# A change to a kernel

A Trainium2 kernel in raw Bass. Each change is traced through the code before it is run; then its result is given, and at the end why.

## The inputs

From the reference program:

~~~python
kernel_name = 'mk_xattn_ffn_d4_seqx_r8_7ae67a'
~~~

The reference program's inputs, by name, type and shape:

~~~text
x: float32 [8, 256, 128]
ctx_1024: float32 [8, 256, 128]
fside_BxSxS2_0: float32 [8, 256, 256]
mask_BxSxS2_bk0: bool [8, 256, 256]
mask_Bx1xSxS2_ik1: int32 [8, 1, 256, 256]
mask_Bx1xSxS2_if1: int32 [8, 1, 256, 256]
L0_xattn_position_bias: float32 [16, 256, 256]
L0_xattn_Wq: float32 [1024, 128]
L0_xattn_Wk: float32 [1024, 128]
L0_xattn_Wv: float32 [1024, 128]
L0_xattn_Wo: float32 [128, 1024]
L0_ffn_keys: float32 [16, 128]
L0_ffn_w1: float32 [16, 512, 128]
L0_ffn_b1: float32 [16, 512]
L0_ffn_w2: float32 [16, 128, 512]
L0_ffn_b2: float32 [16, 128]
L0_ffn_rw: float32 [16, 128]
L0_ffn_rb: float32 [16]
L1_xattn_Wq: float32 [128, 128]
L1_xattn_bq: float32 [128]
L1_xattn_Wk: float32 [128, 128]
L1_xattn_bk: float32 [128]
L1_xattn_Wv: float32 [128, 128]
L1_xattn_bv: float32 [128]
L1_xattn_Wo: float32 [128, 128]
L1_xattn_bo: float32 [128]
L1_ffn_gate_w: float32 [8, 128]
L1_ffn_lb_bias: float32 [8]
L1_ffn_expert_gate_w: float32 [8, 64, 128]
L1_ffn_expert_up_w: float32 [8, 64, 128]
L1_ffn_expert_down_w: float32 [8, 128, 64]
L1_ffn_shared_gate_w: float32 [128, 128]
L1_ffn_shared_up_w: float32 [128, 128]
L1_ffn_shared_down_w: float32 [128, 128]
L2_ffn_gate_w: float32 [16, 128]
L2_ffn_w1: float32 [16, 64, 128]
L2_ffn_w2: float32 [16, 128, 64]
L2_ffn_sfc1: float32 [256, 128]
L2_ffn_sfc2: float32 [256, 128]
L2_ffn_sfc3: float32 [128, 256]
L3_xattn_Wq: float32 [128, 128]
L3_xattn_bq: float32 [128]
L3_xattn_Wk: float32 [128, 128]
L3_xattn_bk: float32 [128]
L3_xattn_Wv: float32 [128, 128]
L3_xattn_bv: float32 [128]
L3_xattn_Wo: float32 [128, 128]
L3_xattn_bo: float32 [128]
L3_ffn_fast_b: float32 [16, 16]
L3_ffn_w_fc: float32 [512, 128]
L3_ffn_w_proj: float32 [128, 512]
L3_ffn_u: float32 [512, 16]
L3_ffn_v: float32 [16, 128]
L3_ffn_gate: float32 []
~~~

## The kernel

This version passes the check below. Parts that the changes do not touch are left out, as marked.

~~~python
from collections import namedtuple
from contextlib import ExitStack
from itertools import product
import numpy as np
import concourse.bass as bass
from concourse import mybir
F32 = mybir.dt.float32
F16 = mybir.dt.float16
BF16 = mybir.dt.bfloat16
I32 = mybir.dt.int32
U32 = mybir.dt.uint32
U8 = mybir.dt.uint8
ALU = mybir.AluOpType
ACT = mybir.ActivationFunctionType
AX = mybir.AxisListType
P = 128
B = 8
S = 256
SB = S // P
D = 128
TILES = B * SB
CHUNK = 512
CT = CHUNK // P
CHUNKS = B * S // CHUNK
H = 16
HG = 4
# ... lines 27 to 31 left out
E1, I1 = 8, 64
E2, I2 = 16, 64
# ... lines 34 to 42 left out
    base = (np.arange(0, DH, 2) + 0.4 * DH) / (1.4 * DH)
    scale = base[None, :] ** (pos / 512.0)[:, None]
# ... lines 45 to 48 left out
    turn = []
# ... lines 50 to 55 left out
    turn = np.stack(turn).reshape(4, SB, P, D).transpose(2, 0, 1, 3)
# ... lines 57 to 62 left out
    expert = (np.arange(EMAX)[:, None, None] == 2 * np.arange(EMAX // 2)[None, :, None] + p[None, None, :] // 64)
# ... lines 64 to 66 left out
    at = np.broadcast_to(np.arange(EMAX, dtype=float), (P, EMAX))
# ... lines 68 to 73 left out
    def __init__(self, eng, sem):
        self.eng, self.sem, self.base, self.n = eng, sem, 0, 0
    def step(self, ins):
        ins.then_inc(self.sem, 1)
        self.n += 1
        return self
    def settle(self):
        self.eng.wait_ge(self.sem, self.base + self.n)
    def turn(self, i, per, first=0):
        self.start, self.per = self.base + self.n, per
        self.base, self.n = i * per + (self.start - first * per), 0
    def turned(self, turns):
        assert self.n == self.per, (self.n, self.per)
        self.base, self.n = self.start + turns * self.per, 0
def wait(eng, sem, value):
    if isinstance(value, int) and value <= 0:
        return
    eng.wait_ge(sem, value)
# ... lines 92 to 94 left out
def build(nc, io, out, upto=99):
    ctx = ExitStack()
    with ctx:
        def sem(name):
            return ctx.enter_context(nc.semaphore(name))
        psum = ctx.enter_context(nc.psum_tensor("bank", [P, 8 * 512], F32))
        bank = [psum[:, k * 512:(k + 1) * 512] for k in range(8)]
        width = 53100
        sbuf = ctx.enter_context(nc.sbuf_tensor("sbuf", [P, width], F32))
        top = [0]
        def take(shape, dt=F32):
# ... lines 106 to 113 left out
            if len(shape) == 3:
                flat = flat.rearrange("p (a b c) -> p a b c", b=shape[1], c=shape[2])
            return flat
        x = take([TILES, D])
        xn_t = take([B * S])
        eye = take([P])
        eye16 = take([P], BF16)
        ones = take([P])
        drop = take([2 * HG, P], BF16)
# ... lines 123 to 128 stand in the diff
        var = take([TILES])
        rstd = take([TILES])
        xn_part = [take([SB, D]) for _ in range(2)]
        near = {name: take(shape) for name, shape in (("keys_t", [EMAX]), ("rw_t", [EMAX]), ("rb", [EMAX]), ("b2", [D]), ("at", [EMAX]))}
        g0, g0b, key2 = (take([EMAX]) for _ in range(3))
        phases = top[0]
        top[0] = 36800
        far = {}
# ... lines 137 to 151 left out
        far_in = sem("far_in")
# ... lines 153 to 158 left out
        FAR_LOADS = len(far)
        x_done = sem("x_done")
        x_steps = [0]
        programs = {"sync": [], "gpsimd": [], "scalar": [], "vector": [], "tensor": []}
        dve_chain = sem("dve_chain")
        chains = {}
        def dve(eng):
            if "v" not in chains:
                chains["v"] = Chain(eng, dve_chain)
            return chains["v"]
# ... lines 169 to 184 left out
        nrm_xn = sem("nrm_xn")
        nrm_turned = sem("nrm_turned")
        nrm_xt = sem("nrm_xt")
        g_const = sem("g_const")
        g_psum = sem("g_psum")
        g_val = sem("g_val")
        g_exp = sem("g_exp")
        g_ready = sem("g_ready")
        g_turned = sem("g_turned")
        g_t = sem("g_t")
        norms = [0]
        count = {"const": 0, "psum": 0, "val": 0, "exp": 0, "ready": 0, "turned": 0}
        top[0] = phases
        gates = take([TILES, EMAX])
        small_gates = take([TILES, EMAX])
        gates_t = take([B * S])
        logits = take([TILES, EMAX])
        top8 = take([TILES, 8])
        index = take([TILES, 8], U32)
        indexf = take([TILES, 8])
        wk = take([TILES, 8])
        wsum = take([TILES])
        wrec = take([TILES])
        hit = take([TILES, EMAX])
        hitw = take([TILES, EMAX])
        assert top[0] <= phases + 4096
        chosen = take([TILES, EMAX])
        sums = take([2 * E1])
        wmean = take([4])
        expert1 = take([E1 // 2, P])
        xn = take([TILES, D])
        body = top[0]
        class Norm:
            def __init__(self, turned=True, whole=False):
                self.base = B * norms[0]
                norms[0] += 1
                self.whole = whole
                self.tbase = B * turns[0]
                turns[0] += turned
            def ready(self, k):
                return self.tbase + k + 1
# ... lines 226 to 237 left out
            def power(self, g, a, b):
                at = slice(SB * a, SB * b)
                g.wait_ge(nrm_dve, self.base + b)
                g.tensor_tensor(rstd[:, at], var[:, at], half[:, at], ALU.pow).then_inc(nrm_rstd, b - a)
# ... lines 242 to 261 left out
            def turn(self, pe, a, b, to):
                pe.wait_ge(nrm_xn, self.base + b)
                for k in range(a, b):
                    for j in range(SB):
                        at = ((k - a) * SB + j) * P
                        last = pe.transpose(to[:, at:at + P], self.tile(k)[:, j, :], eye)
                last.then_inc(nrm_turned, b - a)
            def copy(self, act, a, b, src):
                act.wait_ge(nrm_turned, self.tbase + b)
                act.activation(xn_t[:, a * S:b * S], src[:, 0:(b - a) * S], ACT.Copy).then_inc(nrm_xt, b - a)
        turns = [0]
        def norm(need_t=True):
            nm = Norm(need_t, True)
            at_x = x_steps[0]
            def vector(v):
                wait(v, x_done, at_x)
                nm.stats(v, 0, B)
                for k in range(CHUNKS):
                    nm.scale(v, 2 * k, 2 * k + 2)
            def pool(g):
                nm.power(g, 0, B)
            def tensor(pe):
                for k in range(CHUNKS):
                    if k >= 2:
                        pe.wait_ge(nrm_xt, nm.ready(2 * k - 3))
                    nm.turn(pe, 2 * k, 2 * k + 2, bank[k % 2])
            def scalar(act):
                for k in range(CHUNKS):
                    nm.copy(act, 2 * k, 2 * k + 2, bank[k % 2])
            programs["vector"].append(vector)
            programs["gpsimd"].append(pool)
            if need_t:
                programs["tensor"].append(tensor)
                programs["scalar"].append(scalar)
            return nm
        def gate(layer, nm):
# ... lines 298 to 306 left out
            def wide(col):
                return col.unsqueeze(2).to_broadcast([P, TILES, E])
# ... lines 309 to 314 left out
                    c.step(v.tensor_tensor(L, got, far["lb1"].unsqueeze(1).to_broadcast([P, TILES, E]), ALU.add))
# ... lines 316 to 361 left out
                    v.tensor_scalar(expert1[0:E], far["expert"][0:E, 0:E // 2, :], wmean[0:E, 2:3], None, ALU.mult)\
# ... lines 363 to 377 left out
            def tensor(pe):
# ... lines 379 to 391 left out
                for k in range(CHUNKS):
                    for j in range(CT):
                        last = pe.transpose(bank[4 + k][0:E, j * P:(j + 1) * P], source[:, CT * k + j, 0:E], eye)
                    last.then_inc(g_turned, 1)
            programs["vector"].append(vector)
# ... lines 397 to 403 stand in the diff
            s = {k: sem(L + k) for k in (
# ... lines 405 to 427 left out
            HW = 2 * S
            JOBS, QK = 5, 4
            PER_BATCH, AHEAD = PAIRS, 3
            EXPS = 4
            S_BANK, W_BANK, O_BANK, PR, TR = (0, 1), (2, 3), (4, 5), 6, 7
# ... lines 433 to 435 left out
            VW = GROUPS * (HG * 32 + DH)
# ... lines 437 to 481 left out
            def pool(g):
                def split_(b, k):
# ... lines 484 to 490 left out
                    g.tensor_tensor((qs, ks)[kind][b % 2][:, 2 * pair:2 * pair + 2, :],
                                    x32[:, n, :].rearrange("p (a b) -> p a b", b=S),
                                    high[:, n, :].rearrange("p (a b) -> p a b", b=S), ALU.add).then_inc(s["halved"], 1)
# ... lines 494 to 499 stand in the diff
                    if b == 0:
# ... lines 501 to 560 left out
                def mix(Q, part):
# ... lines 562 to 567 left out
                    for m in range(SB):
                        for j in range(HG):
# ... lines 570 to 572 left out
                            last = pe.matmul(bank[O_BANK[b % 2]][32 * j:32 * j + 32, part * S:part * S + S], lhs,
                                             exps[:, (2 * Q + j // 2) % EXPS, at:at + S], start=g == part == m == 0,
                                             stop=g == GROUPS - 1 and m == SB - 1, skip_group_check=True)
# ... lines 576 to 581 stand in the diff
                        pe.wait_ge(x_done, x0 + b)
# ... lines 583 to 599 left out
                        maxima(0)
# ... lines 601 to 606 stand in the diff
                        scores(u + AHEAD)
                    if u >= 2:
# ... lines 609 to 618 stand in the diff
                act.wait_ge(s["ready"], 3)
                def project(b, k):
                    act.wait_ge(s["projected"], b * JOBS + k + 1)
                    src = job_bank(b, k)
# ... lines 623 to 653 left out
                for u in range(B * PER_BATCH):
                    b, n = divmod(u, PER_BATCH)
                    if masked and n % 2 and u // 2 + 1 < B * GROUPS:
                        maxima(u // 2 + 1)
# ... lines 658 to 665 stand in the diff
                c.step(v.memset(parts, 0.0)).settle()
                c.step(v.memset(part_of[:, :, :, 2], -LIFT)).settle()
                v.tensor_scalar(bqs, bq, DH ** -0.5, None, ALU.mult).then_inc(s["ready"], 1)
# ... lines 669 to 683 left out
            def vector(v):
# ... lines 685 to 687 left out
                def scores(u):
                    v.wait_ge(s["scored"], u + 1)
                    at = slice(2 * (u % 2), 2 * (u % 2) + 2)
                    v.tensor_reduce(row_max[:, (u // 2) % 2, :, at].rearrange("p m j -> p j m"),
                                    s_pair.rearrange("p (j m c) -> p j m c", j=2, c=S), AX.X, ALU.max).then_inc(s["maxed"], 1)
# ... lines 693 to 696 left out
                    v.tensor_scalar(part_of[:, :, :, 0], rm, FLOOR, None, ALU.max).then_inc(s["cut"], 1)
# ... lines 698 to 728 left out
                for u in range(B * PER_BATCH):
# ... lines 730 to 732 left out
                    if u + AHEAD < B * PER_BATCH:
                        scores(u + AHEAD)
                        if (u + AHEAD) % 2:
# ... lines 736 to 747 stand in the diff
                ahead["masks"] = lambda v, k: masks(v, 0, k)
# ... lines 749 to 753 left out
        def wide_attention(nm, after, lead):
# ... lines 755 to 781 left out
            HW = 2 * S
            VS = DH0 + 2
            JOBS, QK, NP, AHEAD, BEHIND = 12, 8, PAIRS, 3, 2
# ... lines 785 to 1190 left out
                    v.tensor_scalar(part_of[:, :, :, 0], rm, FLOOR, None, ALU.max).then_inc(s["cut"], 1)
# ... lines 1192 to 1267 left out
        def experts0(nm, after, ahead):
# ... lines 1269 to 1292 left out
            LOW_AHEAD, ADDED_AHEAD = 4, 2
# ... lines 1294 to 1297 left out
            HT = TILES // 2
# ... lines 1299 to 1320 left out
            def halves(g, k):
                c = slice(k * CHUNK, (k + 1) * CHUNK)
                if k == 0:
                    g.sem_inc(s["low"], LOW_AHEAD)
                g.wait_ge(nrm_xt, nm.ready(2 * k + 1))
                g.tensor_copy(x16[:, 0, c], xn_t[:, c]).then_inc(s["x16"], 1)
                g.wait_ge(s["x16"], 2 * k + 1)
# ... lines 1328 to 1333 stand in the diff
                v.scalar_tensor_tensor(w1_16[p][:, 1, :], w1[p], SCALE, w1_16[p][:, 0, :], ALU.mult, ALU.subtract)
                v.scalar_tensor_tensor(w2_16[p][:, 1, :], w2[p], SCALE, w2_16[p][:, 0, :], ALU.mult, ALU.subtract)\
                 .then_inc(s["w16"], 1)
            def wide(col):
                return col.unsqueeze(2).to_broadcast([P, HT, E0])
# ... lines 1339 to 1357 left out
                    v.tensor_tensor(L, got, g0b.unsqueeze(1).to_broadcast([P, HT, E0]), ALU.add).then_inc(s["val"], 1)
# ... lines 1359 to 1378 left out
            def exps(act, h):
                T = slice(HT * h, HT * h + HT)
                act.wait_ge(s["val"], 2 * h + 2)
                act.activation(wk[:, T, 0:K], wk[:, T, 0:K], ACT.Exp).then_inc(s["exp"], 1)
# ... lines 1383 to 1397 left out
                v.tensor_scalar(small_gates[:, T, :], G, 1 / SCALE, None, ALU.mult).then_inc(s["gates"], 1)
# ... lines 1399 to 1533 left out
            def vector(v):
                c = dve(v)
                def adds(i, n, x_at):
# ... lines 1537 to 1539 left out
                    for j in range(CT):
                        t = CT * k + j
                        last = v.scalar_tensor_tensor(x[:, t, :], bank[4 + n % 2][:, j * P:(j + 1) * P],
                                                      small_gates[:, t, bass.ds(i * 2 + p, 1)], x[:, t, :],
                                                      ALU.mult, ALU.add)
# ... lines 1545 to 1551 stand in the diff
                    if p == 0 and k % 2 == 0:
                        v.wait_ge(s["gates"], k // 2 + 1)
                    adds(0, n, at)
                    at += 1
                    if p:
                        v.wait_ge(s["bias2"], k + 1)
                        xs = x[:, CT * k:CT * k + CT, :]
# ... lines 1559 to 1585 left out
            def append_programs():
                assert x_steps[0] == x0
                x_steps[0] += E0 * CHUNKS + CHUNKS
                programs["sync"].append(sync)
                programs["gpsimd"].append(pool)
                programs["tensor"].append(tensor)
# ... lines 1592 to 1597 stand in the diff
                "acted",
                "hidden",
# ... lines 1600 to 1603 left out
            x0 = x_steps[0]
# ... lines 1605 to 1612 left out
            if layer == 3:
# ... lines 1614 to 1623 left out
                wg, wd = fc_t, proj_t
            else:
                wg, wu, wd = (far[f"w{c}{layer}"] for c in "gud")
                spread = expert1 if layer == 1 else far["expert"]
                SCALE = 2.0 ** 8
# ... lines 1629 to 1637 stand in the diff
                    c = slice(k * CHUNK, (k + 1) * CHUNK)
                    g.tensor_copy(x16[:, 0, c], xn_t[:, c]).then_inc(s["x16"], 1)
                    g.wait_ge(s["x16"], 2 * k + 1)
                    g.tensor_tensor(x16[:, 1, c], xn_t[:, c], x16[:, 0, c], ALU.subtract).then_inc(s["x16"], 1)
            def split_operands(v, c):
                for w, to in ((wg, wg16), (wu, wu16)):
# ... lines 1644 to 1658 stand in the diff
            def gated(t):
                return t < routed
            def tensor(pe):
                pe.sem_inc(s["down"], K)
# ... lines 1663 to 1679 left out
                with pe.Fori(0, CHUNKS // 2) as i:
                    def inner(u):
# ... lines 1682 to 1687 left out
                        else:
                            tu = t - (routed if layer == 2 else 0)
                            for b0, w16, at in ((0, wg16, t), (2, wu16, tu)):
                                if b0 and not up_of(t):
                                    continue
                                for k, (w, xk) in enumerate(((0, 0), (0, 1), (1, 0))):
# ... lines 1694 to 1702 stand in the diff
                        pe.wait_ge(s["hidden"], i * 2 * NT + u + 1 + K)
                        if t == 0:
                            pe.wait_ge(x_done, i * 2 + x0)
                        for j in range(CT):
                            last = pe.matmul(bank[6 + p][:, j * P:(j + 1) * P], hid[:, u % K, j * P:(j + 1) * P],
                                             wd[:, t, :], start=t == 0 and j == 0, stop=t == NT - 1,
                                             skip_group_check=True)
# ... lines 1710 to 1715 left out
            def scalar(act):
                with act.Fori(0, CHUNKS // 2) as i:
                    for u in range(2 * NT):
                        act.wait_ge(s["inner"], i * 2 * NT + u + 1)
                        act.wait_ge(s["hidden"], i * 2 * NT + u + 1)
                        act.activation(acted[:, u % K, :], bank[u % 2][:, :], ACT.Relu if layer == 3 else ACT.Silu,
                                       scale=1.0 if layer == 3 else 1 / SCALE)\
                           .then_inc(s["acted"], 1)
            def vector(v):
                c = dve(v)
                v.sem_inc(s["hidden"], K)
# ... lines 1727 to 1751 left out
                    v.scalar_tensor_tensor(fc_t, bank[1][:, :], far["gate"][:, 0:1], tern, ALU.mult, ALU.add)\
# ... lines 1753 to 1776 left out
            def add(v, i, p):
                v.wait_ge(s["down"], i * 2 * NT + (p + 1) * NT + K)
                xs = x[:, bass.ds((i * 2 + p) * CT, CT), :]
                v.tensor_tensor(xs, bank[6 + p][:, :].rearrange("p (t d) -> p t d", d=D), xs, ALU.add).then_inc(x_done, 1)
# ... lines 1781 to 1788 left out
            if layer < 3:
# ... lines 1790 to 1796 stand in the diff
                "ready",
# ... lines 1798 to 1809 left out
            LOADS = 4
# ... lines 1811 to 1818 stand in the diff
            turn_a = take([2, SB, D])
# ... lines 1820 to 1833 stand in the diff
                tb = turn_b[:, k].rearrange("p t (n two) -> p t n two", two=2)
                sn = turn[:, 2 * k + 1].rearrange("p t (n two) -> p t n two", two=2)
                eng.tensor_tensor(turn_a[:, k], src, turn[:, 2 * k], ALU.mult)
                eng.tensor_tensor(tb[:, :, :, 0], pair[:, :, :, 1], sn[:, :, :, 0], ALU.mult)
                return eng.tensor_tensor(tb[:, :, :, 1], pair[:, :, :, 0], sn[:, :, :, 1], ALU.mult)
# ... lines 1839 to 1861 stand in the diff
                    pe.wait_ge(s["keys"], 2 * b + 2)
                    wait(pe, s["spread"], b)
# ... lines 1864 to 1927 left out
            def scalar(act):
# ... lines 1929 to 1936 left out
                for b in range(B):
# ... lines 1938 to 1950 left out
                    last.then_inc(s["valued"], 1)
# ... lines 1952 to 1966 stand in the diff
                    n = H // 2 * SB
# ... lines 1968 to 1970 left out
                def state(b):
                    v.wait_ge(s["state"], b + 1)
                    wait(v, s["output"], b - 1)
                    v.tensor_tensor(kept[b % 2], bank[5][:, 0:3 * P].rearrange("p (k d) -> p k d", d=P),
                                    far["block"].unsqueeze(1).to_broadcast([P, 3, P]), ALU.mult).then_inc(s["kept"], 1)
                def add(b):
# ... lines 1977 to 1984 stand in the diff
                        add(b - 1)
# ... lines 1986 to 1995 stand in the diff
        def sublayers():
            first, second, third = Norm(), Norm(), Norm()
            ahead = {}
            lead = experts0(second, third, ahead)
            wide_attention(first, second, lead)
# ... lines 2001 to 2012 stand in the diff
            yield
# ... lines 2014 to 2018 left out
        for n, _ in enumerate(sublayers()):
# ... lines 2020 to 2112 left out
~~~

## The check

Each version is built for the chip and then run in the instruction-level simulator with its race detector on. The run must end, and the outputs must be finite and agree with the reference within bounds. A version can fail by a data race, a semaphore race, a deadlock, NaN or inf, wrong values, a read of memory that it has not written, or a refusal by the build. The simulator fills memory that was never written with NaN and refuses most reads of bytes that still belong to an earlier tile.

## Change 1, to the kernel above

~~~diff
--- before.py
+++ after.py
@@ -123,6 +123,7 @@
         split = take([2])
         half = take([TILES])
         drop_col = take([2 * HG])
+        scale_col = take([8])
         warm = take([8])
         stats = take([TILES, 6])
         mv = take([TILES, 2])
@@ -397,7 +398,112 @@
             programs["scalar"].append(scalar)
             programs["tensor"].append(tensor)
             return base["turned"] + CHUNKS
-        def narrow_attention(layer, nm, late=(), ahead=None):
+        class Gate:
+            PARTS = ((0, 12), (12, TILES))
+            CHOSEN = 3
+            def __init__(self, layer, nm):
+                self.layer, self.nm = layer, nm
+                self.E = (0, E1, E2)[layer]
+                self.weights = (None, far["gate1"], far["gate2"])[layer]
+                self.base = dict(count)
+                parts = len(self.PARTS)
+                count["psum"] += parts + (layer == 1)
+                count["val"] += 2 * parts
+                count["exp"] += parts
+                count["ready"] += parts + (layer == 1)
+                count["turned"] += CHUNKS
+            def logits(self, pe, h, to):
+                a, z = self.PARTS[h]
+                E = self.E
+                pe.wait_ge(nrm_xt, self.nm.ready(z // SB - 1))
+                for t in range(a, z):
+                    last = pe.matmul(to[:, (t - a) * E:(t - a + 1) * E], xn_t[:, t * P:(t + 1) * P], self.weights[:, 0:E],
+                                     start=True, stop=True)
+                last.then_inc(g_psum, 1)
+            def read(self, eng, h):
+                eng.wait_ge(g_val, self.base["val"] + 2 * h + 1)
+            def scores(self, v, h, src):
+                c = dve(v)
+                a, z = self.PARTS[h]
+                E, T, n = self.E, slice(a, z), z - a
+                L = logits[:, T, 0:E]
+                got = src[:, 0:n * E].rearrange("p (t e) -> p t e", e=E)
+                v.wait_ge(g_psum, self.base["psum"] + h + 1)
+                v.tensor_tensor(L, got, far["lb1"].unsqueeze(1).to_broadcast([P, n, E]), ALU.add).then_inc(g_val, 1)
+                self.read(v, h)
+                v.tensor_scalar(hit[:, T, 0:E], L, -1.0, None, ALU.mult).then_inc(g_val, 1)
+            def exps(self, act, h):
+                a, z = self.PARTS[h]
+                act.wait_ge(g_val, self.base["val"] + 2 * h + 2)
+                act.activation(hitw[:, a:z, 0:self.E], hit[:, a:z, 0:self.E], ACT.Exp).then_inc(g_exp, 1)
+            def top(self, v, h):
+                c = dve(v)
+                a, z = self.PARTS[h]
+                W = hitw[:, a:z, 0:self.E]
+                v.wait_ge(g_exp, self.base["exp"] + h + 1)
+                c.step(v.tensor_scalar(W, W, 1.0, None, ALU.add)).settle()
+                c.step(v.reciprocal(logits[:, a:z, 0:self.E], W)).settle()
+                for t in range(a, z):
+                    last = v.max(top8[:, t, :], logits[:, t, 0:self.E])
+                c.step(last)
+            def places(self, v, a, z):
+                c = dve(v)
+                c.settle()
+                for t in range(a, z):
+                    last = v.max_index(index[:, t, :], top8[:, t, :], logits[:, t, 0:self.E])
+                c.step(last)
+            def choose(self, v, h):
+                c = dve(v)
+                a, z = self.PARTS[h]
+                E, T, n, K = self.E, slice(a, z), z - a, 2
+                def wide(col):
+                    return col.unsqueeze(2).to_broadcast([P, n, E])
+                c.settle()
+                c.step(v.tensor_copy(indexf[:, T, :], index[:, T, :]))
+                c.step(v.tensor_tensor(wsum[:, T], top8[:, T, 0], top8[:, T, 1], ALU.add)).settle()
+                c.step(v.tensor_scalar(wsum[:, T], wsum[:, T], 1e-8, None, ALU.add)).settle()
+                c.step(v.reciprocal(wrec[:, T], wsum[:, T])).settle()
+                w = wk[:, T, 0:K]
+                c.step(v.tensor_tensor(w, top8[:, T, 0:K], wrec[:, T].unsqueeze(2).to_broadcast([P, n, K]), ALU.mult))
+                c.settle()
+                G, C, Hh, Hw = gates[:, T, 0:E], chosen[:, T, 0:E], hit[:, T, 0:E], hitw[:, T, 0:E]
+                slots = near["at"][:, 0:E].unsqueeze(1).to_broadcast([P, n, E])
+                c.step(v.tensor_tensor(C, slots, wide(indexf[:, T, 0]), ALU.is_equal))
+                c.step(v.tensor_tensor(Hh, slots, wide(indexf[:, T, 1]), ALU.is_equal)).settle()
+                c.step(v.tensor_tensor(G, C, wide(wk[:, T, 0]), ALU.mult))
+                c.step(v.tensor_tensor(Hw, Hh, wide(wk[:, T, 1]), ALU.mult)).settle()
+                c.step(v.tensor_tensor(G, G, Hw, ALU.add))
+                v.tensor_tensor(C, C, Hh, ALU.add).then_inc(g_ready, 1)
+                v.wait_ge(g_ready, self.base["ready"] + h + 1)
+                c.settle()
+            def totals(self, v):
+                E = self.E
+                dve(v).step(v.tensor_reduce(sums[:, 0:E], gates[:, :, 0:E].rearrange("p t e -> p e t"), AX.X, ALU.add))
+                v.tensor_reduce(sums[:, E:2 * E], chosen[:, :, 0:E].rearrange("p t e -> p e t"), AX.X, ALU.add)\
+                 .then_inc(g_ready, 1)
+                dve(v).settle()
+            def total(self, pe, to):
+                E = self.E
+                pe.wait_ge(g_ready, self.base["ready"] + 3)
+                pe.matmul(to[0:E, 0:1], sums[:, 0:E], ones[:, 0:1], start=True, stop=True)
+                pe.matmul(to[0:E, 1:2], sums[:, E:2 * E], ones[:, 0:1], start=True, stop=True).then_inc(g_psum, 1)
+            def mean(self, v, src):
+                c = dve(v)
+                E = self.E
+                v.wait_ge(g_psum, self.base["psum"] + 3)
+                c.step(v.tensor_scalar(wmean[0:E, 0:1], src[0:E, 1:2], 1.0, None, ALU.max)).settle()
+                c.step(v.reciprocal(wmean[0:E, 1:2], wmean[0:E, 0:1])).settle()
+                c.step(v.tensor_tensor(wmean[0:E, 2:3], src[0:E, 0:1], wmean[0:E, 1:2], ALU.mult)).settle()
+            def turn(self, pe, k, to):
+                pe.wait_ge(g_ready, self.base["ready"] + (1 if k < self.CHOSEN else 2))
+                for j in range(CT):
+                    last = pe.transpose(to[0:self.E, j * P:(j + 1) * P], chosen[:, CT * k + j, 0:self.E], eye)
+                last.then_inc(g_turned, 1)
+            def turned(self, eng, k):
+                eng.wait_ge(g_turned, self.base["turned"] + k + 1)
+            def ready(self, eng, k):
+                eng.wait_ge(g_t, self.base["turned"] + k + 1)
+        def narrow_attention(layer, nm, late=(), ahead=None, after=None, lead=None):
             early = ahead is not None
             masked = layer == 1
             L = f"n{layer}_"
@@ -494,6 +600,17 @@
                 for b in range(B):
                     for k in range(QK):
                         split_(b, k)
+                    if after and b == 1:
+                        lead.weights(g)
+                    if after and b >= 2:
+                        after.power(g, b - 2, b - 1)
+                    if after and b >= 3:
+                        lead.halves(g, b - 3)
+                if after:
+                    lead.halves(g, B - 3)
+                    for b in (B - 2, B - 1):
+                        after.power(g, b, b + 1)
+                        lead.halves(g, b)
             def tensor(pe):
                 pe.wait_ge(far_in, 16 * FAR_LOADS)
                 def project(b, k):
@@ -576,6 +693,8 @@
                     last.then_inc(s["mixed"], 1)
                 def out(b):
                     pe.wait_ge(s["normed"], b + 1)
+                    if after and b == B - 2:
+                        lead.gate.read(pe, 0)
                     if b + 2 < B:
                         pe.wait_ge(s["evacuated"], (b + 2) * JOBS + JOBS)
                     elif b:
@@ -601,6 +720,10 @@
                 for u in range(B * PER_BATCH):
                     b, n = divmod(u, PER_BATCH)
                     weigh(u)
+                    if after and b >= 2 and n == 2:
+                        after.turn(pe, b - 2, b - 1, bank[TR])
+                    if after and b >= 2 and n == 3:
+                        pe.wait_ge(nrm_xt, after.ready(b - 2))
                     if n % 2 and u // 2 + 1 < B * GROUPS:
                         maxima(u // 2 + 1)
                     if u + AHEAD < B * PER_BATCH:
@@ -609,10 +732,15 @@
                         mix(u // 2 - 1, n % 2)
                     if b + 1 < B and n < JOBS:
                         project(b + 1, n)
+                    if after and b == B - 1 and n == 3:
+                        pe.wait_ge(x_done, x0 + B - 2)
+                        lead.gate.logits(pe, 0, bank[PR])
                     if b and n == 5:
                         out(b - 1)
                 for part in range(2):
                     mix(B * GROUPS - 1, part)
+                if after:
+                    after.turn(pe, B - 2, B - 1, bank[TR])
                 out(B - 1)
             def scalar(act):
                 act.wait_ge(far_in, 16 * FAR_LOADS)
@@ -658,8 +786,13 @@
                     expo(u)
                     if not masked and n % 2 and u // 2 + 1 < B * GROUPS:
                         maxima(u // 2 + 1)
+                    if after and b >= 2 and n == 2:
+                        after.copy(act, b - 2, b - 1, bank[TR])
                     if b + 1 < B and n < JOBS:
                         project(b + 1, n)
+                if after:
+                    lead.gate.exps(act, 0)
+                    after.copy(act, B - 2, B - 1, bank[TR])
             def first(v):
                 c = dve(v)
                 v.wait_ge(far_in, 16 * FAR_LOADS)
@@ -736,12 +869,29 @@
                             cut((u + AHEAD) // 2)
                     if masked and b + 1 < B and n in (4, 6):
                         masks(v, b + 1, n // 2 - 2)
+                    if after and b >= 2 and n == 1:
+                        after.scale(v, b - 2, b - 1)
                     if b and n == 2:
                         norm_out(b - 1)
                     if b and n == 6:
                         out(b - 1)
+                    if after and b and n == 7:
+                        v.wait_ge(x_done, x0 + b)
+                        after.stats(v, b - 1, b)
+                    if after and b == B - 1 and n == 4:
+                        lead.gate.scores(v, 0, bank[PR])
+                if after:
+                    after.scale(v, B - 2, B - 1)
+                    lead.gate.top(v, 0)
                 norm_out(B - 1)
+                if after:
+                    lead.gate.places(v, 0, 8)
                 out(B - 1)
+                if after:
+                    v.wait_ge(x_done, x0 + B)
+                    after.stats(v, B - 1, B)
+                    lead.gate.places(v, 8, 12)
+                    after.scale(v, B - 1, B)
             if early:
                 ahead["sync"] = lambda sp: loads(sp, 0)
                 ahead["first"] = first
@@ -1328,6 +1478,8 @@
                 g.tensor_tensor(x16[:, 1, c], xn_t[:, c], x16[:, 0, c], ALU.subtract).then_inc(s["x16"], 1)
             def split(v, i, p):
                 c = dve(v)
+                if isinstance(i, int) and i == p == 0:
+                    v.sem_inc(s["added"], ADDED_AHEAD)
                 v.wait_ge(w_in[p], i * 48 + 48)
                 v.tensor_scalar(w1_16[p][:, 0, :], w1[p], SCALE, None, ALU.mult)
                 c.step(v.tensor_scalar(w2_16[p][:, 0, :], w2[p], SCALE, None, ALU.mult)).settle()
@@ -1545,7 +1697,6 @@
                     last.then_inc(x_done, 1)
                     v.wait_ge(x_done, x_at + 1)
                     v.sem_inc(s["added"], 1)
-                v.sem_inc(s["added"], ADDED_AHEAD)
                 at = x0
                 for n in range(2 * CHUNKS):
                     p, k = divmod(n, CHUNKS)
@@ -1592,6 +1743,192 @@
                 programs["scalar"].append(scalar)
                 programs["vector"].append(vector)
             return Lead(load, bias, halves, split, logits0, logits_read, choose, exps, weigh, up, gelu, append_programs)
+        FeedLead = namedtuple("FeedLead", "gate weights halves programs")
+        def routed_feed_forward(layer, nm, after, ahead):
+            s = {k: sem(f"f{layer}_" + k) for k in (
+                "inner",
+                "acted",
+                "hidden",
+                "down",
+                "x16",
+                "w16",
+                "spread",
+            )}
+            x0 = x_steps[0] + B
+            E, NT = E1, 5
+            routed = E // 2
+            SCALE = 2.0 ** 8
+            LAG = 2
+            RING = 4
+            gate = Gate(layer, nm)
+            inners = [(c, routed) for c in range(CHUNKS)] + [(c, t) for c in range(CHUNKS) for t in range(routed)]
+            downs = [(c, t) for c in range(CHUNKS) for t in [routed] + list(range(routed))]
+            inner_no = {ct: k for k, ct in enumerate(inners)}
+            down_no = {ct: k for k, ct in enumerate(downs)}
+            wg, wu, wd, spread = far["wg1"], far["wu1"], far["wd1"], far["expert"]
+            top[0] = 32064
+            x16 = take([2, B * S], F16)
+            wg16, wu16 = take([2, NT * P], F16), take([2, NT * P], F16)
+            spread16 = take([routed * P], F16)
+            gates16 = take([B * S], F16)
+            assert top[0] <= 36800
+            top[0] = body
+            acted = take([RING, CHUNK])
+            hid = take([CHUNKS + RING, CHUNK])
+            assert top[0] <= 18752
+            HIGH, LOW, ROWS = slice(0, E), slice(32, 32 + E), 64
+            PASSES = ((0, 0), (0, 1), (1, 0))
+            SPREADS, DOWNS, LOGITS, TOTALS, TURNED = (4, 5), (6, 7), 5, 7, 7
+            def slot(m):
+                return m if m < CHUNKS else CHUNKS + m % RING
+            def weights(g):
+                g.memset(spread16[0:ROWS], 0.0)
+                g.memset(gates16[0:ROWS], 0.0).then_inc(s["w16"], 1)
+                g.memset(scale_col, SCALE).then_inc(s["w16"], 1)
+                g.wait_ge(s["w16"], 2)
+                at = 2
+                for w, to in ((wg, wg16), (wu, wu16)):
+                    flat = w.rearrange("p t c -> p (t c)")
+                    g.tensor_tensor(flat, flat, scale_col[:, 0:1].to_broadcast([P, NT * P]), ALU.mult).then_inc(s["w16"], 1)
+                    g.wait_ge(s["w16"], at + 1)
+                    g.tensor_copy(to[:, 0, :], flat).then_inc(s["w16"], 1)
+                    g.wait_ge(s["w16"], at + 2)
+                    g.tensor_tensor(to[:, 1, :], flat, to[:, 0, :], ALU.subtract).then_inc(s["w16"], 1)
+                    at += 3
+            WEIGHTS = 8
+            def halves(g, k):
+                cols = slice(k * S, (k + 1) * S)
+                g.wait_ge(nrm_xt, nm.ready(k))
+                g.tensor_copy(x16[:, 0, cols], xn_t[:, cols]).then_inc(s["x16"], 1)
+                g.wait_ge(s["x16"], 2 * k + 1)
+                g.tensor_tensor(x16[:, 1, cols], xn_t[:, cols], x16[:, 0, cols], ALU.subtract).then_inc(s["x16"], 1)
+            def tensor(pe):
+                def inner(m):
+                    c, t = inners[m]
+                    if m < CHUNKS:
+                        pe.wait_ge(s["x16"], 4 * c + 4)
+                    if m == 0:
+                        pe.wait_ge(s["w16"], WEIGHTS)
+                    if m >= 2:
+                        pe.wait_ge(s["hidden"], m - 1)
+                    if t < routed:
+                        gate.ready(pe, c)
+                        pe.wait_ge(s["spread"], 1)
+                    cols = slice(c * CHUNK, (c + 1) * CHUNK)
+                    for b0, w16 in ((0, wg16), (2, wu16)):
+                        for k, (w, xk) in enumerate(PASSES):
+                            last = pe.matmul(bank[b0 + m % 2][:, :], w16[:, w, t * P:(t + 1) * P], x16[:, xk, cols],
+                                             start=k == 0, stop=k == 2)
+                    if t < routed:
+                        last = pe.matmul(bank[SPREADS[m % 2]][:, :], spread16[0:ROWS, t * P:(t + 1) * P],
+                                         gates16[0:ROWS, cols], start=True, stop=True)
+                    last.then_inc(s["inner"], 1)
+                def down(d):
+                    c, t = downs[d]
+                    m = inner_no[c, t]
+                    pe.wait_ge(s["hidden"], m + 1)
+                    first = t == routed
+                    if first and c >= 1:
+                        pe.wait_ge(x_done, x0 + c - 1)
+                    for j in range(CT):
+                        last = pe.matmul(bank[DOWNS[c % 2]][:, j * P:(j + 1) * P], hid[:, slot(m), j * P:(j + 1) * P],
+                                         wd[:, t, :], start=first and j == 0, stop=t == routed - 1, skip_group_check=True)
+                    last.then_inc(s["down"], 1)
+                for m in range(2):
+                    inner(m)
+                pe.wait_ge(nrm_xt, nm.ready(B - 2))
+                nm.turn(pe, B - 1, B, bank[TURNED])
+                gate.logits(pe, 1, bank[LOGITS])
+                for k in range(CHUNKS - 1):
+                    if k == 1:
+                        gate.read(pe, 1)
+                    if k >= 2:
+                        gate.ready(pe, k - 2)
+                    gate.turn(pe, k, bank[SPREADS[k % 2]])
+                gate.total(pe, bank[TOTALS])
+                gate.ready(pe, 1)
+                gate.turn(pe, CHUNKS - 1, bank[SPREADS[(CHUNKS - 1) % 2]])
+                for m in range(2, CHUNKS):
+                    inner(m)
+                d = 0
+                for m in range(CHUNKS, len(inners) + LAG):
+                    if m < len(inners):
+                        inner(m)
+                    while d < len(downs) and inner_no[downs[d]] <= m - LAG:
+                        down(d)
+                        d += 1
+            def scalar(act):
+                nm.copy(act, B - 1, B, bank[TURNED])
+                gate.exps(act, 1)
+                for k in range(CHUNKS):
+                    gate.turned(act, k)
+                    src = bank[SPREADS[k % 2]][0:E, :]
+                    cols = slice(k * CHUNK, (k + 1) * CHUNK)
+                    act.activation(gates16[HIGH, cols], src, ACT.Copy)
+                    act.activation(gates16[LOW, cols], src, ACT.Copy).then_inc(g_t, 1)
+                for m in range(len(inners)):
+                    act.wait_ge(s["inner"], m + 1)
+                    wait(act, s["hidden"], m - RING + 1)
+                    act.activation(acted[:, m % RING, :], bank[m % 2][:, :], ACT.Silu, scale=1 / SCALE).then_inc(s["acted"], 1)
+            def vector(v):
+                c = dve(v)
+                def hidden(m):
+                    chunk, t = inners[m]
+                    v.wait_ge(s["acted"], m + 1)
+                    if m >= CHUNKS + RING:
+                        v.wait_ge(s["down"], down_no[inners[m - RING]] + 1)
+                    a, h = acted[:, m % RING, :], hid[:, slot(m), :]
+                    last = v.scalar_tensor_tensor(h, bank[2 + m % 2][:, :], 1 / SCALE, a, ALU.mult, ALU.mult)
+                    if t < routed:
+                        c.step(last).settle()
+                        last = v.tensor_tensor(h, h, bank[SPREADS[m % 2]][:, :], ALU.mult)
+                    last.then_inc(s["hidden"], 1)
+                def add(k):
+                    v.wait_ge(s["down"], (k + 1) * NT)
+                    xs = x[:, k * CT:(k + 1) * CT, :]
+                    v.tensor_tensor(xs, bank[DOWNS[k % 2]][:, :].rearrange("p (t d) -> p t d", d=D), xs, ALU.add)\
+                     .then_inc(x_done, 1)
+                    v.wait_ge(x_done, x0 + k + 1)
+                    after.stats(v, 2 * k, 2 * k + 2)
+                gate.choose(v, 0)
+                gate.scores(v, 1, bank[LOGITS])
+                gate.top(v, 1)
+                gate.places(v, 12, TILES)
+                gate.choose(v, 1)
+                gate.totals(v)
+                for m in range(2):
+                    hidden(m)
+                gate.mean(v, bank[TOTALS])
+                flat = spread[0:E, 0:routed, :].rearrange("p t c -> p (t c)")
+                c.step(v.tensor_scalar(spread16[HIGH], flat, wmean[0:E, 2:3], None, ALU.mult)).settle()
+                v.scalar_tensor_tensor(spread16[LOW], flat, wmean[0:E, 2:3], spread16[HIGH], ALU.mult, ALU.subtract)\
+                 .then_inc(s["spread"], 1)
+                for m in range(2, len(inners)):
+                    hidden(m)
+                    k = (m - CHUNKS - LAG - 1) // routed - 1
+                    if (m - CHUNKS - LAG - 1) % routed == 0 and k >= 0:
+                        add(k)
+                    if (m - CHUNKS - LAG - 1) % routed == 2 and k >= 0:
+                        after.scale(v, 2 * k, 2 * k + 2)
+                        ahead["rotate"](v, k)
+                after.scale(v, B - 4, B - 2)
+                ahead["rotate"](v, CHUNKS - 2)
+                add(CHUNKS - 1)
+                after.scale(v, B - 2, B)
+            def pool(g):
+                ahead["zeros"](g)
+                for k in range(CHUNKS):
+                    for b in (2 * k, 2 * k + 1):
+                        ahead["keys"](g, b)
+                    after.power(g, 2 * k, 2 * k + 2)
+            def append_programs():
+                assert x_steps[0] == x0
+                x_steps[0] += CHUNKS
+                programs["tensor"].append(tensor)
+                programs["scalar"].append(scalar)
+                programs["vector"].append(vector)
+                programs["gpsimd"].append(pool)
+            return FeedLead(gate, weights, halves, append_programs)
         def feed_forward(layer, nm, waits):
             s = {k: sem(f"f{layer}_" + k) for k in (
                 "inner",
@@ -1629,9 +1966,9 @@
                 NU = wu.shape[1]
                 x16 = take([2, B * S], F16)
                 wg16, wu16 = take([2, NT * P], F16), take([2, NU * P], F16)
-                spread16 = take([2, routed * P], F16)
-                gates16 = take([2, B * S], F16)
-                SPREAD_PASSES = ((0, 0), (1, 0)) if layer == 1 else ((0, 0), (0, 1))
+                spread16 = take([routed * P], F16)
+                gates16 = take([B * S], F16)
+                HIGH, LOW, ROWS = slice(0, E), slice(32, 32 + E), 64
             def pool(g):
                 g.wait_ge(nrm_xt, nm.ready(B - 1))
                 for k in range(CHUNKS):
@@ -1644,15 +1981,20 @@
                     flat = w.rearrange("p t c -> p (t c)")
                     c.step(v.tensor_scalar(to[:, 0, :], flat, SCALE, None, ALU.mult)).settle()
                     v.scalar_tensor_tensor(to[:, 1, :], flat, SCALE, to[:, 0, :], ALU.mult, ALU.subtract)
+                v.memset(spread16[0:ROWS], 0.0)
+                c.step(v.memset(gates16[0:ROWS], 0.0)).settle()
                 for q, n in waits:
                     v.wait_ge(q, n)
                 flat = spread[0:E, 0:routed, :].rearrange("p t c -> p (t c)")
-                c.step(v.tensor_copy(spread16[0:E, 0, :], flat))
-                c.step(v.tensor_copy(gates16[0:E, 0, :], gates_t[0:E, :])).settle()
+                gt = gates_t[0:E, :]
+                c.step(v.tensor_copy(spread16[HIGH], flat))
+                c.step(v.tensor_copy(gates16[HIGH], gt)).settle()
                 if layer == 1:
-                    last = v.tensor_tensor(spread16[0:E, 1, :], flat, spread16[0:E, 0, :], ALU.subtract)
+                    v.tensor_copy(gates16[LOW], gt)
+                    last = v.tensor_tensor(spread16[LOW], flat, spread16[HIGH], ALU.subtract)
                 else:
-                    last = v.tensor_tensor(gates16[0:E, 1, :], gates_t[0:E, :], gates16[0:E, 0, :], ALU.subtract)
+                    v.tensor_copy(spread16[LOW], flat)
+                    last = v.tensor_tensor(gates16[LOW], gt, gates16[HIGH], ALU.subtract)
                 last.then_inc(s["w16"], 1)
             def up_of(t):
                 return layer == 1 or (layer == 2 and t >= routed)
@@ -1694,9 +2036,8 @@
                                     last = pe.matmul(bank[b0 + u % 2][:, :], w16[:, w, at * P:(at + 1) * P],
                                                      x16[:, xk, cols], start=k == 0, stop=k == 2)
                         if gated(t):
-                            for k, (w, gk) in enumerate(SPREAD_PASSES):
-                                last = pe.matmul(bank[4 + u % 2][:, :], spread16[0:E, w, t * P:(t + 1) * P],
-                                                 gates16[0:E, gk, cols], start=k == 0, stop=k == 1)
+                            last = pe.matmul(bank[4 + u % 2][:, :], spread16[0:ROWS, t * P:(t + 1) * P],
+                                             gates16[0:ROWS, cols], start=True, stop=True)
                         last.then_inc(s["inner"], 1)
                     def down(u):
                         p, t = divmod(u, NT)
@@ -1790,7 +2131,7 @@
                 programs["gpsimd"].append(pool)
             if layer == 3:
                 programs["sync"].append(sync)
-        def retention(nm):
+        def retention(nm, ahead):
             s = {k: sem("r_" + k) for k in (
                 "rotated",
                 "keys",
@@ -1811,8 +2152,8 @@
             c_in = [sem(f"r_c_in{k}") for k in range(LOADS)]
             x0 = x_steps[0]
             x_steps[0] += B
-            top[0] = body
             C = P // 2
+            top[0] = 18752
             tok = take([TILES, D])
             key = take([TILES, D])
             query = [take([SB, D]) for _ in range(2)]
@@ -1820,14 +2161,16 @@
             turn_b = take([2, SB, D])
             VW = HG * (GROUPS * 32 + DH)
             val = [take([SB, VW]) for _ in range(2)]
+            q_t = [take([S]) for _ in range(2)]
+            q_own = [take([HG, S]) for _ in range(2)]
+            kept = [take([3, P]) for _ in range(2)]
+            assert top[0] <= 32064
+            top[0] = body
             out_t = take([SB, 2, C])
             k_t = [take([S]) for _ in range(2)]
-            q_t = [take([S]) for _ in range(2)]
-            q_own = [take([HG, S]) for _ in range(2)]
             prob = [take([H // 2, SB, C]) for _ in range(4)]
+            assert top[0] <= 18752
             scored = psum[:, 0:GROUPS * 512].rearrange("p (g j t c) -> p g j t c", j=HG, t=SB, c=C)
-            kept = [take([3, P]) for _ in range(2)]
-            assert top[0] <= 36800
             turn = far["turn"].rearrange("p (k t d) -> p k t d", k=4, d=D)
             def rotated(eng, src, k):
                 pair = src.rearrange("p t (n two) -> p t n two", two=2)
@@ -1839,23 +2182,22 @@
             def out_at(half):
                 return bank[6 + half][:, 0:SB * C]
             def sync(sp):
-                wait(sp, x_done, x0)
+                wait(sp, x_done, x0 - CHUNKS)
                 per = TILES // LOADS
                 for k in range(LOADS):
                     sp.dma_start(tok[:, k * per:k * per + per], io["ctx"][:, k * per:k * per + per, :])\
                       .then_inc(c_in[k], 16)
-            def pool(g):
-                g.wait_ge(x_done, x0)
+            def zeros(g):
+                g.wait_ge(x_done, x0 - CHUNKS)
                 for p in range(2):
                     g.memset(val[p], 0.0).then_inc(s["ready"], 1)
-                g.wait_ge(far_in, 16 * FAR_LOADS)
-                for b in range(B):
-                    at = slice(b * SB, (b + 1) * SB)
-                    g.wait_ge(c_in[b * SB * LOADS // TILES], 16)
-                    wait(g, s["keys"], 2 * b)
-                    rotated(g, tok[:, at, :], 1).then_inc(s["keys"], 1)
-                    g.wait_ge(s["keys"], 2 * b + 1)
-                    g.tensor_tensor(key[:, at, :], turn_a[:, 1], turn_b[:, 1], ALU.add).then_inc(s["keys"], 1)
+            def keys(g, b):
+                at = slice(b * SB, (b + 1) * SB)
+                g.wait_ge(c_in[b * SB * LOADS // TILES], 16)
+                wait(g, s["keys"], 2 * b)
+                rotated(g, tok[:, at, :], 1).then_inc(s["keys"], 1)
+                g.wait_ge(s["keys"], 2 * b + 1)
+                g.tensor_tensor(key[:, at, :], turn_a[:, 1], turn_b[:, 1], ALU.add).then_inc(s["keys"], 1)
             def tensor(pe):
                 def turn_pe(b):
                     pe.wait_ge(s["rotated"], b + 1)
@@ -1952,15 +2294,15 @@
                     if b:
                         gather(b - 1)
                 gather(B - 1)
+            def rotate(v, b):
+                c = dve(v)
+                v.wait_ge(nrm_xn, nm.base + b + 1)
+                wait(v, s["turned"], b - 1)
+                wait(v, s["rotated"], b)
+                c.step(rotated(v, xn[:, b * SB:(b + 1) * SB, :], 0)).settle()
+                v.tensor_tensor(query[b % 2], turn_a[:, 0], turn_b[:, 0], ALU.add).then_inc(s["rotated"], 1)
             def vector(v):
                 c = dve(v)
-                v.wait_ge(far_in, 16 * FAR_LOADS)
-                v.wait_ge(nrm_xn, nm.base + B)
-                def rotate(b):
-                    wait(v, s["turned"], b - 1)
-                    wait(v, s["rotated"], b)
-                    c.step(rotated(v, xn[:, b * SB:(b + 1) * SB, :], 0)).settle()
-                    v.tensor_tensor(query[b % 2], turn_a[:, 0], turn_b[:, 0], ALU.add).then_inc(s["rotated"], 1)
                 def mask(b, k):
                     v.wait_ge(s["scored"], 2 * b + k + 1)
                     wait(v, s["mixed"], 2 * (b - 2) + k + 1)
@@ -1977,8 +2319,6 @@
                     v.wait_ge(s["back"], b + 1)
                     xs = x[:, b * SB:(b + 1) * SB, :]
                     v.tensor_tensor(xs, bank[6][:, S:2 * S].rearrange("p (t d) -> p t d", d=D), xs, ALU.add)                     .then_inc(x_done, 1)
-                rotate(0)
-                rotate(1)
                 for b in range(B):
                     mask(b, 0)
                     if b:
@@ -1986,10 +2326,13 @@
                     mask(b, 1)
                     state(b)
                     if b + 2 < B:
-                        rotate(b + 2)
+                        rotate(v, b + 2)
                 add(B - 1)
+            def rotate_first(v, k):
+                if k in (1, 2):
+                    rotate(v, k - 1)
+            ahead["zeros"], ahead["keys"], ahead["rotate"] = zeros, keys, rotate_first
             programs["sync"].append(sync)
-            programs["gpsimd"].append(pool)
             programs["tensor"].append(tensor)
             programs["scalar"].append(scalar)
             programs["vector"].append(vector)
@@ -2001,12 +2344,14 @@
             lead.programs()
             yield
             yield
-            narrow_attention(1, third, late=((4, 6, 1), (6, 8, 4)), ahead=ahead)
+            fourth, fifth = Norm(), Norm(False, True)
+            beside = {}
+            lead = routed_feed_forward(1, fourth, fifth, beside)
+            narrow_attention(1, third, late=((4, 6, 1), (6, 8, 4)), ahead=ahead, after=fourth, lead=lead)
             yield
-            nm = norm()
-            feed_forward(1, nm, [(g_t, gate(1, nm)), (g_const, 1)])
+            lead.programs()
             yield
-            retention(norm(need_t=False))
+            retention(fifth, beside)
             yield
             nm = norm()
             feed_forward(2, nm, [(g_t, gate(2, nm))])
~~~

### Trace

1. The hunks, in order.
- `scale_col = take([8])`: eight words before `phases`.
- New class `Gate`: layer-1 gate in parts of tiles 0–11 and 12–15; semaphores `g_psum`, `g_val`, `g_exp`, `g_ready`, `g_turned`, `g_t`.
- `narrow_attention(... after, lead)`: fourth norm, fp16 halves and gate part 0 run inside; banks 6 (`PR`), 7 (`TR`).
- `experts0`: `sem_inc(s["added"], ADDED_AHEAD)` moves from `vector` to `split(v, 0, 0)`.
- `routed_feed_forward`: unrolled layer-1 feed-forward; SBUF `body`..18752 and 32064..36800; all 8 banks.
- `feed_forward`: `spread16`/`gates16` become rows 0–63, one matmul.
- `retention(nm, ahead)`: buffers move to 18752..32064; zeros, keys and two rotations run beside the feed-forward.
- `sublayers`: new wiring.

2. Space, in words. Up to `drop`: 2048+2048+128+64+128+512 = 4928. The rest to `phases`: 2+16+8+8+8+96+32+16+16+512+192+48 = 954, so `phases` = 5882. Gate buffers are 3872, then 256+16+4+512+2048, so `body` = 12590. `acted` 2048 and `hid` 4096 end at 18734, which is 72 bytes below 18752 (padding in `take` is left out). The upper block is 2048+1280+256+1024 = 4608, ending at 36672. Retention's upper block is 2048+2048+512+512+512+2176+512+2048+768 = 11136, ending at 29888; its lower block ends at 17454. All asserts hold.

3. Norm counters. `first, second, third` take bases 0, 8, 16; `fourth` 24, `fifth` 32, both after them. `fifth` is `Norm(False, True)`, so `turns` stays consistent for the next `norm()`. `x0 = x_steps[0] + B` is taken before narrow attention adds its 8, so the assert in `append_programs` holds.

4. Does the pool block narrow attention? After splits of batch 2 it does `after.power(g, 0, 1)`, which needs `stats` at vector b=1, n=7. That trip needs scores of (2,2), hence only splits of batch 2. Middle trip b=3: `power(1)` needs stats at b=2, n=7; `halves(0)` needs the copy at act b=2, n=2, which needs `scale` at vector b=2, n=1. All precede. Last: `halves(5)`, `power(6)`, `halves(6)`, `power(7)`, `halves(7)`, each with its producer in the tail. No cycle.

5. Bank 7 in narrow attention. PE turns at n=2 and waits `nrm_xt` at n=3, before the next `maxima`. Can the turn overwrite a maxima that act still reads? Maxima(9) at u=17 serves units 18 and 19, and `weigh(18)` stands before the turn at u=18; whether it waits for act's product is in left-out lines, as is `job_bank`. No printed line shows a clash.

6. Bank 6 at b=7, n=3: `pe.wait_ge(x_done, x0 + B - 2)` orders it behind the add of out(5). The logits of tiles 0–11 need `ready(5)`, just awaited. `out(6)` at n=5 then waits `lead.gate.read(pe, 0)`, met by vector at n=4. Closed.

7. Gate arithmetic. `hit` = -L, Exp on act, plus 1, reciprocal: a sigmoid. `v.max` gets 8 elements. Dependent vector steps are separated by `settle` or a self-wait; `wmean` is sum over max(count, 1). Counts: psum 3, val 4, exp 2, ready 3, turned 4, equal to the increments issued.

8. `weights`: `w16` is 1, 2, then 3, 4, 5 and 6, 7, 8; PE waits 8. The in-place scaling of `flat` is awaited before each read. The `far` weights arrive by DMA; the pool's splits follow act's evacuation, and act waited `far_in`. `scale_col` is written before use.

9. Feed-forward start. PE: inner(0), inner(1), turn of batch 7 to bank 7, logits to bank 5, gate turns to 4, 5, 4, total to 7, last turn to 5. Turn k=1 waits `gate.read(pe, 1)`, k=2 waits g_t+1, k=3 waits g_t+2. Act copies gates before its first Silu; vector does `totals` before hidden(0), so PE's `total` is served. No deadlock. Bank 7 total follows `ready(7)`, so the batch-7 copy is over.

10. Is bank 4 free for inner(4), when `gate.ready(pe, 0)` asks one copy only? Inner(4) also waits hidden ≥ 3, so Silu 2 has run, after all four gate copies on act. Closed.

11. Rings. Hidden(8) waits for the down of inner 4, `downs[1]`, issued at PE m=6. Act at m waits hidden m-3, freeing `acted` slot m%4. At PE m=13 the first down of chunk 2 waits x0+1, from add(0) after hidden(11); PE has already issued the five downs of chunk 0 at m=9. Chunk 3 at m=17 waits x0+2, from add(1) after hidden(15). At m=19 vector does add(2); add(3) follows the loop. No cycle.

12. Bits in the down banks: `start=first and j == 0` clears the whole bank, the other columns overwrite, later tiles add, as the Trainium skill's PSUM page states for `first_mm`.

13. Legality and values. `gates16[LOW]` at partition 32 is read from PSUM partition 0 by act; the `spread16[LOW]` operation has its inputs in one quadrant and only its output at 32. Rows outside HIGH and LOW are zeroed, so a 64-row contraction gives high plus low. Layer 2 mirrors this with the gate residual in LOW.

14. Retention beside it. `tok` and `val` wait for `x_done` at narrow attention's end. `rotate` at m=17 and after the loop follows `scale` of chunks 0 and 1 through 3; it waits `nrm_xn`. Pool does zeros and keys, then power; nothing in it waits for retention's PE.

15. Can retention's PE now start before vector's add(3) reads bank 7? `rotated` can be 1 by then. `out_at` uses banks 6 and 7, but its mix needs `prob` from `mask`, behind add(3) on vector. The bank of `turn_pe` is left out. Banks 0–5 are free, since the downs waited for hidden(19).

16. The moved `added` increment comes earlier in vector's order, once for i = p = 0. The caller is left out.

17. The riskiest access is the early `turn_pe` beside add(3); the next is the upper block written while narrow attention's own left-out buffers live. The mix itself is closed by vector order after add(3), and every count traced agrees. No printed fault was found; the forecast is a pass, with doubt from unseen placements.

Verdict before the run: it passes the check (chance of passing: 75 in 100).

### Result

The version passed the check. It also gave the right result on a Trainium2 chip.

## Why change 1 passed

A near version deadlocked:

~~~text
DeadlockException: Deadlock detected!
simulate(): machine quiescent with 22 timeline(s) still parked — deadlock:
  core 0 I-1294: parked on SemWait { wait: SyncWait { sync_type: semaphore, id: 124, ant_name: Some("nrm_stats"), wait_mode: sem_ge_imm, wait_value: Some(48), wait_reg: None }, receive_overhead_ns: 8 }
  core 0 I-16588: parked on SemWait { wait: SyncWait { sync_type: semaphore, id: 206, ant_name: Some("r_rotated"), wait_mode: sem_ge_imm, wait_value: Some(2), wait_reg: None }, receive_overhead_ns: 12 }
[cut]
~~~

From that version to this one:

~~~diff
--- before.py
+++ after.py
@@ -1912,4 +1912,6 @@
                         after.scale(v, 2 * k, 2 * k + 2)
                         ahead["rotate"](v, k)
+                after.scale(v, B - 4, B - 2)
+                ahead["rotate"](v, CHUNKS - 2)
                 add(CHUNKS - 1)
                 after.scale(v, B - 2, B)
~~~

The change moves `rotate(0)` and `rotate(1)` out of retention's vector program into the feed-forward's, so that program, in its loop or after it, must supply both. With 20 inners, `(m - CHUNKS - LAG - 1) % routed == 2` and k >= 0 hold only at m = 13 (k = 0) and m = 17 (k = 1). The slot for k = 2 would be m = 21, but the loop ends at 19. `if k in (1, 2): rotate(v, k - 1)` turns k = 1 into `rotate(v, 0)`, and only k = 2 gives `rotate(v, 1)`.

The two lines after the loop, `after.scale(v, B - 4, B - 2)` and `ahead["rotate"](v, CHUNKS - 2)`, do the missing trip. They bring `rotated` to 2 and scale batches 4 and 5.

The near version lacks exactly these lines. `r_rotated` then stops at 1, and I-16588 waits for 2: likely `pe.wait_ge(s["rotated"], b + 1)` with b = 1. The next rotation, `rotate(v, 2)`, could not supply it, since it also waits for 2. The wait on `nrm_stats` for 48 is likely downstream: the layer-2 norm has base 40, and 40 + 8 = 48.

The rule comes from the code and the message: every wait value needs that many increments already reachable.

The trace in hindsight. Step 14 came nearest: it saw a rotation after the loop, but never counted that the loop stops before k = 2, so the line the near version lacked went unnamed.

False in step 14: "`scale` of chunks 0 and 1 through 3"; the rotation after the loop follows chunks 0 to 2, and chunk 3 is scaled later.

False in step 4: "each with its producer in the tail"; the producers of `halves(5)` and `power(6)` stand in the loop at b = 7, and that of `halves(7)` in the feed-forward.

In step 15 "`rotated` can be 1 by then" is short: both rotations precede `add(CHUNKS - 1)`, so 2.

Steps 5, 8, 15 and 16 leaned on left-out lines; the pass settles their doubts for this run.

To carry over. When work is hung on a remainder slot of an unrolled pipeline loop, list the trips that meet it and compare the increments with every wait value; the last slot can fall beyond the loop's end and need a copy after it.
